# A change to a kernel

A Trainium2 kernel in raw Bass. Each change is traced through the code before it is run; then its result is given, and at the end why.

## The inputs

From the reference program:

~~~python
kernel_name = 'mk_vit_tower_d1_tok_img1024_r4_d8f67f'
~~~

The reference program's inputs, by name, type and shape:

~~~text
x: float32 [16, 3, 96, 96]
L0_tok_W: float32 [256, 768]
L0_tok_b: float32 [256]
L0_tok_class_token: float32 [1, 1, 256]
L0_tok_pos_embedding: float32 [1, 37, 256]
L0_attn_w_q: float32 [256, 256]
L0_attn_w_k: float32 [256, 256]
L0_attn_w_v: float32 [256, 256]
L0_attn_w_o: float32 [256, 256]
L0_attn_rel_emb: float32 [65, 16]
L0_ffn_gate_w: float32 [32, 256]
L0_ffn_gate_bias: float32 [32]
L0_ffn_w_gate: float32 [32, 128, 256]
L0_ffn_w_up: float32 [32, 128, 256]
L0_ffn_w_down: float32 [32, 256, 128]
L0_ffn_sh_gate: float32 [256, 256]
L0_ffn_sh_up: float32 [256, 256]
L0_ffn_sh_down: float32 [256, 256]
~~~

## The kernel

This version passes the check below. Parts that the changes do not touch are left out, as marked.

~~~python
from contextlib import ExitStack
import numpy as np
import concourse.bass as bass
from concourse import mybir
F32 = mybir.dt.float32
F32R = mybir.dt.float32r
ALU = mybir.AluOpType
ACT = mybir.ActivationFunctionType
AX_X = mybir.AxisListType.X
B, L, D = 16, 37, 256
NP = L - 1
T = B * L
KP = 768 // 128
MC = D // 128
HB = B // 2
TH = HB * L
TP = HB * NP
HD = 16
E, INTER = 32, 128
NSH = 2
G, GE, TKG, TOPK = 8, 4, 4, 8
SCALE = 2.5
NEG = -1e18
EPS = 1e-5
IPS = 4
SPH = MC * HB // IPS
NSTEP = 2 * SPH
HPM = 3
MPI = 3
HR = HPM * L
CH = MPI * IPS
PAIR = 2 * L
IW = MPI * HR
DEPTH = 4
WARM_UP, FILL = 4, 16
LAG = 2
ZW = 2 * L - 1
YW = 3 * L - 1
ROW = CH * YW + L
STEP = HR * (ROW + 1)
NE = NSH + E
QD = 5
RING = 4
WE = 3 * 2 * 128
C_BIAS = 0
C_CLS = C_BIAS + MC
C_POS = C_CLS + MC
C_COS = C_POS + MC * L
C_SIN = C_COS + L
C_QM = C_SIN + L
C_OM = C_QM + 8
C_REL = C_OM + 2
C_GW = C_REL + L
C_GB = C_GW + MC * E
C_LOW = C_GB + E
C_EPS = C_LOW + G * G
C_ONE = C_EPS + 1
C_ID = C_ONE + 128
C_ALL = C_ID + 128
def build(nc, emb, cst, rel_v, wattn, wexp, out):
    zd = nc.dram_tensor("rel_scores", (NSTEP, STEP), F32)
    yd = nc.dram_tensor("probs", (NSTEP, STEP), F32)
    cd = nc.dram_tensor("combine", (E, T), F32).ap()
    with ExitStack() as ctx:
        def sem(name):
            return ctx.enter_context(nc.semaphore(name))
        def sb(name, shape, dt=F32, scope=ctx):
            return scope.enter_context(nc.sbuf_tensor(name, shape, dt))
        ps = ctx.enter_context(nc.psum_tensor("ps", [128, 8, 512], F32))
# ... lines 70 to 84 left out
        qk = sb("qk", [128, 2, MC, TH], F32, attn)
        qksw = sb("qksw", [128, 2, MC, TH], F32, attn)
        qkc = sb("qkc", [128, 2, MC, TH], F32, attn)
        qrot = sb("qrot", [128, MC, TH], F32, attn)
        ke = sb("ke", [128, MC, B, PAIR], F32, attn)
        ve = sb("ve", [PAIR, B, D], F32, attn)
# ... lines 91 to 98 left out
        first = ExitStack()
        vt = sb("vt", [HR, 6, D], F32, first)
        first.close()
        pt = sb("pt", [PAIR, 2, IPS, IW], F32, attn)
        first = ExitStack()
        em = sb("em", [128, KP, D + 2 * TP], F32, first)
        first.close()
        qbd = sb("qbd", [128, MC, HB, IW], F32, attn)
# ... lines 107 to 116 left out
        NT = T // PAIR
# ... lines 118 to 135 left out
        wat_in = [sem(f"wat_in{m}") for m in range(4)]
        cst_in, relv_in, v_moved = sem("cst_in"), sem("relv_in"), sem("v_moved")
# ... lines 138 to 145 left out
        mean_done, d_ready, sq_ready, var_done = sem("mean_done"), sem("d_ready"), sem("sq_ready"), sem("var_done")
        sd_ready, rs_ready, xn_ready = sem("sd_ready"), sem("rs_ready"), sem("xn_ready")
        qk_done, qk_ready = sem("qk_done"), sem("qk_ready")
        v_done, v_copied = sem("v_done"), sem("v_copied")
        shuf_ready, sin_ready, cos_ready = sem("shuf_ready"), sem("sin_ready"), sem("cos_ready")
        qrot_ready, krot_ready = sem("qrot_ready"), sem("krot_ready")
        qbd_dve, qbd_act, qbd_zero = sem("qbd_dve"), sem("qbd_act"), sem("qbd_zero")
        ke_rel, zmask_ready, y_zero = sem("ke_rel"), sem("zmask_ready"), sem("y_zero")
        score_done, score_copied = sem("score_done"), sem("score_copied")
# ... lines 155 to 168 left out
        def half(t):
            return slice(t * TH, (t + 1) * TH)
        def col(a, n):
            return cs[:, a:a + n]
        ident = cs[:, C_ID:C_ID + 128]
        mean_w = cs[:, C_ONE:C_ONE + 128]
        hv = hT[:, :, :].rearrange("p m (b n) -> p m b n", n=L)
        def where(st):
            t, s, q = st // SPH, (st % SPH) // (HB // IPS), st % (HB // IPS)
            return t, s, t * HB + q * IPS
        def score_banks(st):
            return 4 + 2 * (st % 2)
        def rows(dram, width, shift, st):
            return bass.AP(dram, st * STEP, [[L * (ROW + shift), HPM], [ROW, L], [1, CH * width]])
        def shifted_rows(dram, width, shift, st, start):
            return bass.AP(dram, st * STEP + start, [[ROW + shift, HR], [width, CH], [1, L]])
        block = ctx.enter_context(nc.Block())
        @block.sync
        def _(sp):
            for c in range(0, KP, 2):
                sp.dma_start(em[:, c, 0:D + TP], emb[c][:, 0:D + TP]).then_inc(em_in[c], 16)
            sp.dma_start(wat[:, 0, :, :], wattn[:, 0, :, :]).then_inc(wat_in[0], 16)
            for c in range(0, KP, 2):
                sp.dma_start(em[:, c, D + TP:D + 2 * TP], emb[c][:, D + TP:D + 2 * TP]).then_inc(em2_in[c], 16)
            for mat in range(1, 4):
                sp.dma_start(wat[:, mat, :, :], wattn[:, mat, :, :]).then_inc(wat_in[mat], 16)
            for n in range(RING):
                sp.dma_start(wst[:, n, :], wexp[n]).then_inc(wt_in[n], 16)
            def scores_in(st):
                sp.wait_ge(z_out[st], 16)
                if st >= DEPTH:
                    sp.wait_ge(sum_ready, st - DEPTH + 1)
                sp.dma_start(rl[:, st % DEPTH, :, :], shifted_rows(zd, ZW, -1, st, L - 1)).then_inc(z_in[st], 16)
            def probs_out(st):
                sp.wait_ge(prob_ready, st + 1)
                sp.dma_start(rows(yd, YW, 1, st), yb[:, st % DEPTH, :, :].rearrange("p c k -> p (c k)")).then_inc(y_out[st], 16)
            def probs_in(st):
                sp.wait_ge(y_out[st], 16)
                sp.dma_start(yb[:, st % DEPTH, :, YW - L:YW], shifted_rows(yd, YW, 1, st, 0)).then_inc(y_in[st], 16)
            for i in range(NSTEP + 2):
                if i == 2:
                    probs_in(0)
                    sp.wait_ge(v_copied, 6)
                    for r in range(3):
                        n = (B - r + 2) // 3
                        sp.dma_start(ve[0:L, r:B:3, :], vt[r * L:(r + 1) * L, 0:n, :]).then_inc(v_moved, 16)
                if i < NSTEP:
                    scores_in(i)
                if i > 2:
                    probs_in(i - 2)
                if 1 <= i <= NSTEP:
                    probs_out(i - 1)
            def weights(n, slot):
                sp.wait_ge(whi_ready, n - RING + 1)
                sp.wait_ge(wlo_ready, n - RING + 1)
                sp.dma_start(wst[:, slot, :], wexp[n] if type(n) is int else
                             wexp[bass.ds(n, 1)].rearrange("o p w -> (o p) w")).then_inc(wt_in[slot], 16)
            def combine(n, slot):
                sp.wait_ge(act_ready, 2 * (n - RING) + 3)
                row = cd[n - NSH:n - NSH + 1, :] if type(n) is int else cd[bass.ds(n - NSH, 1), :]
                sp.dma_start(cb[:, slot, :], row.broadcast_to([128, T])).then_inc(cb_in[slot], 16)
            weights(RING, 0)
            sp.wait_ge(combT_ready, 2)
            sp.dma_start(cd, cT[:, :]).then_inc(comb_out, 16)
            sp.wait_ge(comb_out, 16)
            for n in range(NSH, RING):
                sp.dma_start(cb[:, n, :], cd[n - NSH:n - NSH + 1, :].broadcast_to([128, T])).then_inc(cb_in[n], 16)
            with sp.Fori(0, (NE - 2 - RING) // RING) as turn_of_ring:
                n0 = turn_of_ring * RING + RING
# ... lines 238 to 243 left out
            for t in range(2):
                sp.wait_ge(out_ready, MC * (t + 1))
                sp.dma_start(out.rearrange("m p t -> p m t")[:, :, half(t)], oT[:, :, half(t)]).then_inc(out_done, 16)
            sp.wait_ge(out_done, 32)
        @block.tensor
        def _(pe):
            def mean(t, bank):
                for m in range(MC):
                    mm = nc.tensor.matmul(ps[:, bank, 0:TH], mean_w, hT[:, m, half(t)],
                                          start=(m == 0), stop=(m == MC - 1))
                mm.then_inc(mean_done, 1)
            def variance(k, t, bank):
                pe.wait_ge(sq_ready, 2 * k + t + 1)
                for m in range(MC):
                    mm = nc.tensor.matmul(ps[:, bank, 0:TH], mean_w, xn[:, m, half(t)],
                                          start=(m == 0), stop=(m == MC - 1))
                mm.then_inc(var_done, 1)
            def query_key(t, mat):
                for s in range(MC):
                    for m in range(MC):
                        mm = nc.tensor.matmul(ps[:, 4 - 4 * t + 2 * mat + s, 0:TH],
                                              wat[:, mat, m, s * 128:(s + 1) * 128], dT[:, m, half(t)],
                                              start=(m == 0), stop=(m == MC - 1))
                mm.then_inc(qk_done, 1)
            def keep_clock(count, bank):
                for _ in range(count):
                    nc.tensor.matmul(ps[:, bank, 0:256], idle[:, 0:128], idle[:, :], start=True, stop=True)
            def embed(t, arrived, chunks):
                for c in chunks:
                    pe.wait_ge(arrived[c], 16)
                    if t == 0:
                        keep_clock(2, 0)
                    for m in range(MC):
                        mm = nc.tensor.matmul(ps[:, 4 + 2 * t + m, 0:TP], em[:, c, m * 128:(m + 1) * 128],
                                              em[:, c, D + t * TP:D + (t + 1) * TP],
                                              start=(c == 0), stop=(c == KP - 1))
                        if c == KP - 1:
                            mm.then_inc(proj_done, 1)
            pe.wait_ge(idle_ready, 1)
            keep_clock(WARM_UP, 0)
# ... lines 284 to 286 left out
            pe.wait_ge(h_ready, 2 * MC)
            mean(0, 0)
            embed(1, em2_in, range(2, 4))
            pe.wait_ge(wat_in[0], 16)
            pe.wait_ge(d_ready, 1)
            query_key(0, 0)
            variance(0, 0, 2)
            embed(1, em2_in, range(4, KP))
            pe.wait_ge(h_ready, 3 * MC)
            mean(1, 1)
            pe.wait_ge(wat_in[1], 16)
            query_key(0, 1)
            variance(0, 1, 3)
            pe.wait_ge(sd_ready, 2)
            query_key(1, 0)
            query_key(1, 1)
            def values():
                pe.wait_ge(wat_in[2], 16)
                pe.wait_ge(xn_ready, 2)
                pe.wait_ge(qk_ready, 4)
                for i in range(6):
                    n = min(HR, T - i * HR)
                    for m in range(MC):
                        mm = nc.tensor.matmul(ps[0:n, i // 2, (i % 2) * D:(i % 2 + 1) * D],
                                              xn[:, m, i * HR:i * HR + n], wat[:, 2, m, :],
                                              start=(m == 0), stop=(m == MC - 1))
                    if i % 2:
                        mm.then_inc(v_done, 1)
            def scores_wait(st):
                t, s, b0 = where(st)
                if st == 0:
                    pe.wait_ge(ke_rel, MC)
                    pe.wait_ge(qk_ready, 2)
                    pe.wait_ge(qbd_zero, 1)
                if st % SPH == 0:
                    pe.wait_ge(krot_ready, t + 1)
                if st % (HB // IPS) == 0:
                    pe.wait_ge(qbd_dve, QD * (MC * t + s + 1))
                    pe.wait_ge(qbd_act, (8 - QD) * (MC * t + s + 1))
                if st >= 2:
                    pe.wait_ge(score_copied, 2 * (st - 1))
            def scores_image(st, i):
                    t, s, b0 = where(st)
                    for m in range(MPI):
                        c = i * MPI + m
                        mm = nc.tensor.matmul(
                            ps[0:HR, score_banks(st) + c // 6, (c % 6) * PAIR:(c % 6 + 1) * PAIR],
                            qbd[:, s, b0 % HB + i, m * HR:(m + 1) * HR], ke[:, s, b0 + i, :],
                            start=True, stop=True)
                    if i == IPS - 1:
                        mm.then_inc(score_done, 1)
            def turn_wait(st):
                pe.wait_ge(y_in[st], 16)
                if st == 0:
                    pe.wait_ge(v_copied, 6)
            def turn_image(st, i):
                    u = st * IPS + i
                    if u >= 2:
                        pe.wait_ge(pt_odd if u % 2 else pt_even, u // 2)
                    for m in range(MPI):
                        mm = nc.tensor.transpose(ps[0:PAIR, u % 2, m * HR:(m + 1) * HR],
                                                 yb[:, st % DEPTH, i * MPI + m, L - 1:YW], ident[0:HR, 0:HR])
                    mm.then_inc(tr_done, 1)
            def context_wait(st):
                pe.wait_ge(pt_even, 2 * (st + 1))
                pe.wait_ge(pt_odd, 2 * (st + 1))
                if st == 0:
                    pe.wait_ge(relv_in, 16)
                    pe.wait_ge(v_moved, 48)
                if st >= 2:
                    pe.wait_ge(ctx_ready, st - 1)
            def context_image(st, i):
                    t, s, b0 = where(st)
                    for j in range(4):
                        mm = nc.tensor.matmul(ps[32 * j:32 * j + 32, 2 + st % 2, i * PAIR:(i + 1) * PAIR],
                                              ve[:, b0 + i, s * 128 + 32 * j:s * 128 + 32 * j + 32],
                                              pt[:, st % 2, i, j * PAIR:(j + 1) * PAIR], start=True, stop=True)
                    if i == IPS - 1:
                        mm.then_inc(ctx_done, 1)
            def project(t, bank):
                pe.wait_ge(ctx_ready, SPH * (t + 1))
                pe.wait_ge(wat_in[3], 16)
                for m in range(MC):
                    for s in range(MC):
                        mm = nc.tensor.matmul(ps[:, bank + m, 0:TH], wat[:, 3, s, m * 128:(m + 1) * 128],
                                              ctxT[:, s, half(t)], start=(s == 0), stop=(s == MC - 1))
                    mm.then_inc(wo_done, 1)
            for i in range(NSTEP + DEPTH + 1):
                if i == DEPTH + SPH + 1:
                    pe.wait_ge(score_copied, 2 * NSTEP)
                    project(0, 4)
                if i == DEPTH + SPH + 2:
                    pe.wait_ge(h2_ready, MC)
                    mean(0, 6)
                if i == DEPTH + SPH + 3:
                    variance(1, 0, 7)
                if i < NSTEP:
                    scores_wait(i)
                if 0 <= i - DEPTH < NSTEP:
                    turn_wait(i - DEPTH)
                if 0 <= i - DEPTH - 1 < NSTEP:
                    context_wait(i - DEPTH - 1)
                for k in range(IPS):
                    if 0 <= i - DEPTH < NSTEP:
                        turn_image(i - DEPTH, k)
                    if i < NSTEP:
                        scores_image(i, k)
                    if 0 <= i - DEPTH - 1 < NSTEP:
                        context_image(i - DEPTH - 1, k)
                if i == 1:
                    values()
                if i == DEPTH - 1:
                    keep_clock(FILL, 3)
            def gate_up(n, slot, t, pair_free):
                if t == 0:
                    pe.wait_ge(whi_ready, n + 1)
                    pe.wait_ge(wlo_ready, n + 1)
                if pair_free is not None:
                    pe.wait_ge(gu_ready, pair_free)
                for mat, done in ((0, gate_done), (1, up_done)):
                    k = 0
                    for m in range(MC):
                        a = (2 * mat + m) * 128
                        for w, x in ((whi, xhi), (whi, xlo), (wlo, xhi)):
                            mm = nc.tensor.matmul(ps[:, 2 * t + mat, 0:TH], w[:, slot, a:a + 128],
                                                  x[:, m, half(t)], start=(k == 0), stop=(k == 3 * MC - 1))
                            k += 1
                    mm.then_inc(done, 1)
            def down(u, slot, r, t, start=False, stop=False):
                pe.wait_ge(ahi_ready, u + 1)
                pe.wait_ge(alo_ready, u + 1)
                for m in range(MC):
                    a = (4 + m) * 128
                    for k, (w, x) in enumerate(((whi, ahi), (whi, alo), (wlo, ahi))):
                        mm = nc.tensor.matmul(ps[:, 4 + 2 * t + m, 0:TH], w[:, slot, a:a + 128], x[:, r, :],
                                              start=(start and k == 0), stop=(stop and k == 2),
                                              skip_group_check=True)
                mm.then_inc(down_done, 1)
            def logits(t):
                pe.wait_ge(xn_ready, 2 + t + 1)
                for i in range(NT // 2 * t, NT // 2 * (t + 1)):
                    for m in range(MC):
                        mm = nc.tensor.matmul(ps[0:PAIR, 7, i * E:(i + 1) * E], xn[:, m, i * PAIR:(i + 1) * PAIR],
                                              cs[:, C_GW + m * E:C_GW + (m + 1) * E],
                                              start=(m == 0), stop=(m == MC - 1))
                mm.then_inc(logit_done, 1)
            pe.wait_ge(xhi_ready, 1)
            pe.wait_ge(xlo_ready, 1)
# ... lines 435 to 467 left out
            def expert(n, slot):
                for t in range(2):
                    gate_up(n, slot, t, 2 * n + t - 1)
                    down(2 * (n - 2) + t, (slot - 2) % RING, (2 * slot + t) % RING, t)
# ... lines 472 to 481 left out
        def _(dve):
            nc.vector.memset(idle[:, :], 0.0).then_inc(idle_ready, 1)
            dve.wait_ge(cst_in, 16)
            for m in range(MC):
                nc.vector.tensor_tensor(hv[:, m, :, 0], col(C_CLS + m, 1).broadcast_to([128, B]),
                                        col(C_POS + m * L, 1).broadcast_to([128, B]), ALU.add).then_inc(h_ready, 1)
            def centre(k, t, bank):
                dve.wait_ge(mean_done, 2 * k + t + 1)
                nc.vector.tensor_tensor(dT[:, :, half(t)], hT[:, :, half(t)],
                                        ps[:, bank, 0:TH].unsqueeze(1).broadcast_to([128, MC, TH]),
                                        ALU.subtract).then_inc(d_ready, 1)
            def deviation(k, t):
                dve.wait_ge(sd_ready, 2 * k + t + 1)
                nc.vector.reciprocal(rs[:, half(t)], sd[:, half(t)]).then_inc(rs_ready, 1)
                dve.wait_ge(rs_ready, 2 * k + t + 1)
            def embed(t):
                for m in range(MC):
                    dve.wait_ge(proj_done, 2 * t + m + 1)
                    nc.vector.scalar_tensor_tensor(
                        out=hv[:, m, t * HB:(t + 1) * HB, 1:L],
                        in0=ps[:, 4 + 2 * t + m, 0:TP].rearrange("p (b n) -> p b n", n=NP),
                        scalar=col(C_BIAS + m, 1),
                        in1=cs[:, C_POS + m * L + 1:C_POS + (m + 1) * L].unsqueeze(1).broadcast_to([128, HB, NP]),
                        op0=ALU.add, op1=ALU.add).then_inc(h_ready, 1)
            for t in range(2):
                embed(t)
                centre(0, t, t)
            swap = [i ^ 1 for i in range(32)]
            def rotate(t):
                deviation(0, t)
                if t == 1:
                    dve.wait_ge(cos_ready, 1)
                for mat in range(2):
                    dve.wait_ge(qk_done, 2 * t + mat + 1)
                    nc.vector.tensor_tensor(qk[:, mat, :, :], ps[:, 4 - 4 * t + 2 * mat:6 - 4 * t + 2 * mat, 0:TH],
                                            rs[:, half(t)].unsqueeze(1).broadcast_to([128, MC, TH]),
                                            ALU.mult).then_inc(qk_ready, 1)
                dve.wait_ge(qk_ready, 2 * t + 2)
                nc.vector.stream_shuffle(qksw[:, :, :, :], qk[:, :, :, :], swap).then_inc(shuf_ready, 1)
                dve.wait_ge(shuf_ready, t + 1)
                v = qksw[:, :, :, :].rearrange("p a s (b n) -> p (a s b) n", n=L)
                nc.vector.tensor_tensor(v, v, col(C_SIN, L).unsqueeze(1).broadcast_to([128, 4 * HB, L]),
                                        ALU.mult).then_inc(sin_ready, 1)
                dve.wait_ge(sin_ready, t + 1)
                dve.wait_ge(cos_ready, t + 1)
                if t == 1:
                    dve.wait_ge(qbd_act, (8 - QD) * MC)
                nc.vector.tensor_tensor(qrot[:, :, :], qksw[:, 0, :, :], qkc[:, 0, :, :],
                                        ALU.add).then_inc(qrot_ready, 1)
                nc.vector.tensor_tensor(ke[:, :, t * HB:(t + 1) * HB, 0:L],
                                        qksw[:, 1, :, :].rearrange("p s (b n) -> p s b n", n=L),
                                        qkc[:, 1, :, :].rearrange("p s (b n) -> p s b n", n=L),
                                        ALU.add).then_inc(krot_ready, 1)
            def block_diagonal(t):
                dve.wait_ge(qrot_ready, t + 1)
                for s in range(MC):
                    if t == 1:
                        dve.wait_ge(score_done, 2 * (s + 1))
                    for h in range(QD):
                        nc.vector.tensor_scalar(qbd[:, s, :, h * L:(h + 1) * L],
                                                qrot[:, s, :].rearrange("p (b n) -> p b n", n=L),
                                                col(C_QM + h, 1), None, ALU.mult).then_inc(qbd_dve, 1)
            rotate(0)
            block_diagonal(0)
            rotate(1)
            def softmax_top(st):
                x = sc[:, st % DEPTH, :, :]
                dve.wait_ge(z_in[st], 16)
                dve.wait_ge(score_copied, 2 * (st + 1))
                nc.vector.tensor_tensor(x, x, rl[:, st % DEPTH, :, :], ALU.add).then_inc(sum_ready, 1)
                dve.wait_ge(sum_ready, st + 1)
                nc.vector.tensor_reduce(st_mx[:, :], x, AX_X, ALU.max).then_inc(max_ready, 1)
                dve.wait_ge(max_ready, st + 1)
                nc.vector.tensor_tensor(x, x, st_mx[:, :].unsqueeze(2).broadcast_to([HR, CH, L]),
                                        ALU.subtract).then_inc(shift_ready, 1)
            def softmax_bottom(st):
                dve.wait_ge(exp_ready, st + 1)
                nc.vector.tensor_reduce(st_sum[:, :], sc[:, st % DEPTH, :, :], AX_X, ALU.add).then_inc(den_ready, 1)
                dve.wait_ge(den_ready, st + 1)
                if st >= DEPTH:
                    dve.wait_ge(prob_ready, st - DEPTH + 1)
                nc.vector.reciprocal(st_inv[:, st % DEPTH, :], st_sum[:, :]).then_inc(inv_ready, 1)
            def turn_copy(st, i):
                u = st * IPS + i
                dve.wait_ge(tr_done, u + 1)
                if st == 0:
                    dve.wait_ge(v_moved, 48)
                if st >= 2:
                    dve.wait_ge(ctx_done, st - 1)
                nc.vector.tensor_copy(pt[:, st % 2, i, :], ps[0:PAIR, u % 2, 0:IW]).then_inc(pt_odd, 1)
            def context_add(st):
                t, s, b0 = where(st)
                dve.wait_ge(ctx_half, st + 1)
                nc.vector.scalar_tensor_tensor(
                    out=ctxT[:, s, b0 * L:(b0 + IPS) * L].rearrange("p (i q) -> p i q", q=L),
                    in0=ps[:, 2 + st % 2, 0:IPS * PAIR].rearrange("p (i k) -> p i k", k=PAIR)[:, :, L:PAIR],
                    scalar=col(C_OM + 1, 1), in1=cth[:, st % 2, :, :],
                    op0=ALU.mult, op1=ALU.add).then_inc(ctx_ready, 1)
            def residual(t, bank):
                for m in range(MC):
                    dve.wait_ge(wo_done, 2 * t + m + 1)
                    nc.vector.tensor_tensor(hT[:, m, half(t)], hT[:, m, half(t)], ps[:, bank + m, 0:TH],
                                            ALU.add).then_inc(h2_ready, 1)
            def normalise(t):
                deviation(1, t)
                nc.vector.tensor_tensor(xn[:, :, half(t)], dT[:, :, half(t)],
                                        rs[:, half(t)].unsqueeze(1).broadcast_to([128, MC, TH]),
                                        ALU.mult).then_inc(xn_ready, 1)
            def split_x(t):
                dve.wait_ge(xhi_ready, t + 1)
                nc.vector.tensor_tensor(xlo[:, :, half(t)], xn[:, :, half(t)],
                                        xhi[:, :, half(t)].bitcast(F32), ALU.subtract).then_inc(xlo_ready, 1)
            def split_low(n, slot, slot_free=None):
                dve.wait_ge(whi_ready, n + 1)
                if slot_free is not None:
                    dve.wait_ge(down_done, slot_free)
                nc.vector.tensor_tensor(wlo[:, slot, :], wst[:, slot, :], whi[:, slot, :].bitcast(F32),
                                        ALU.subtract).then_inc(wlo_ready, 1)
            for i in range(NSTEP + DEPTH + 1):
                st_turn, st_soft, st_ctx = i - DEPTH, i - LAG, i - DEPTH - 1
                if 0 <= st_turn < NSTEP:
                    turn_copy(st_turn, 1)
                if 0 <= st_soft < NSTEP:
                    softmax_top(st_soft)
                if 0 <= st_turn < NSTEP:
                    turn_copy(st_turn, 3)
                if 0 <= st_soft < NSTEP:
                    softmax_bottom(st_soft)
                if i == 3:
                    block_diagonal(1)
                if 2 <= i <= NSH + 2:
                    split_low(i - 2, i - 2)
                if i == DEPTH + SPH + 1:
                    residual(0, 4)
                if i == DEPTH + SPH + 2:
                    centre(1, 0, 6)
                if 0 <= st_ctx < NSTEP:
                    context_add(st_ctx)
                if i == DEPTH + SPH + 3:
                    normalise(0)
                    split_x(0)
            def gate_times_up(u, t, r, ring_free=None):
                dve.wait_ge(silu_ready, u + 1)
                dve.wait_ge(up_done, u + 1)
                if ring_free is not None:
                    dve.wait_ge(act_ready, ring_free)
                nc.vector.tensor_tensor(gu[:, r, :], sg[:, t, :], ps[:, 2 * t + 1, 0:TH],
                                        ALU.mult).then_inc(gu_ready, 1)
            def act_low(u, r, ring_free=None):
                dve.wait_ge(ahi_ready, u + 1)
                if ring_free is not None:
                    dve.wait_ge(down_done, ring_free)
                nc.vector.tensor_tensor(alo[:, r, :], ac[:, r, :], ahi[:, r, :].bitcast(F32),
                                        ALU.subtract).then_inc(alo_ready, 1)
            count = [0]
            def routed(ins):
                count[0] += 1
                ins.then_inc(route, 1)
                dve.wait_ge(route, count[0])
            def route_groups():
                dve.wait_ge(sig_ready, 1)
                routed(nc.vector.tensor_tensor(g_sc[:, :, :], g_s[:, :, :],
                                               cs[0:PAIR, C_GB:C_GB + E].unsqueeze(1).broadcast_to([PAIR, NT, E]),
                                               ALU.add))
                q = g_sc[:, :, :].rearrange("p t (g e) -> p (t g) e", e=GE)
                nc.vector.tensor_tensor(g_pair[:, :, 0:3], q[:, :, 0:3], q[:, :, 1:4], ALU.add)
                nc.vector.tensor_tensor(g_pair[:, :, 3:5], q[:, :, 0:2], q[:, :, 2:4], ALU.add)
                routed(nc.vector.tensor_tensor(g_pair[:, :, 5:6], q[:, :, 0:1], q[:, :, 3:4], ALU.add))
                routed(nc.vector.tensor_reduce(g_gs[:, :, :].rearrange("p t g -> p (t g)"), g_pair[:, :, :],
                                               AX_X, ALU.max))
# ... lines 652 to 666 left out
            def route_top():
                for i in range(NT):
                    ins = nc.vector.max(g_top[:, i, :], g_mk[:, i, :])
                routed(ins)
                for i in range(NT):
                    ins = nc.vector.match_replace(g_rep[:, i, :], g_top[:, i, :], g_mk[:, i, :], -3e38)
                routed(ins)
            def route_weights():
                routed(nc.vector.tensor_tensor(g_sel[:, :, :], g_rep[:, :, :], g_mk[:, :, :], ALU.not_equal))
                routed(nc.vector.tensor_tensor(g_w[:, :, :], g_s[:, :, :], g_sel[:, :, :], ALU.mult))
                routed(nc.vector.tensor_reduce(g_sum[:, :], g_w[:, :, :], AX_X, ALU.add))
                routed(nc.vector.tensor_scalar(g_sum[:, :], g_sum[:, :], 1e-20, None, ALU.add))
                routed(nc.vector.reciprocal(g_inv[:, :], g_sum[:, :]))
                routed(nc.vector.tensor_scalar(g_inv[:, :], g_inv[:, :], SCALE, None, ALU.mult))
                nc.vector.tensor_tensor(g_cw[:, :, :], g_w[:, :, :],
                                        g_inv[:, :].unsqueeze(2).broadcast_to([PAIR, NT, E]),
                                        ALU.mult).then_inc(comb_ready, 1)
# ... lines 684 to 707 left out
            def expert(n, slot, last):
                if not last:
                    split_low(n + 1, (slot + 1) % RING, 2 * (n + 1 - RING) + 2)
                for t in range(2):
                    u = 2 * n + t
                    gate_times_up(u, t, (2 * slot + t) % RING, u - RING + 1)
                    act_low(u - 2, (2 * slot + 2 + t) % RING, u - 2 - RING + 1)
# ... lines 715 to 729 left out
        def _(act):
# ... lines 731 to 733 left out
            for c in range(1, KP, 2):
                act.dma_start(em[:, c, D + TP:D + 2 * TP], emb[c][:, D + TP:D + 2 * TP]).then_inc(em2_in[c], 16)
            act.dma_start(ve[L:PAIR, :, :], rel_v.unsqueeze(1).broadcast_to([L, B, D])).then_inc(relv_in, 16)
            def squares(k, t):
                act.wait_ge(d_ready, 2 * k + t + 1)
                nc.scalar.activation(xn[:, :, half(t)], dT[:, :, half(t)], ACT.Square).then_inc(sq_ready, 1)
            def root(k, t, bank):
                act.wait_ge(var_done, 2 * k + t + 1)
                nc.scalar.activation(sd[:, half(t)], ps[:, bank, 0:TH], ACT.Sqrt,
                                     bias=col(C_EPS, 1)).then_inc(sd_ready, 1)
            def load_table(k, function):
                nc.scalar.activation(warm[:, k:k + 1], col(C_EPS, 1), function).then_inc(warm_done, 1)
            act.wait_ge(cst_in, 16)
            load_table(0, ACT.Sqrt)
            for t in range(2):
                squares(0, t)
                root(0, t, 2 + t)
            load_table(1, ACT.Exp)
            def block_diagonal(t):
                act.wait_ge(qrot_ready, t + 1)
                for s in range(MC):
                    if t == 1:
                        act.wait_ge(score_done, 2 * (s + 1))
                    for h in range(QD, 8):
                        nc.scalar.activation(qbd[:, s, :, h * L:(h + 1) * L],
                                             qrot[:, s, :].rearrange("p (b n) -> p b n", n=L), ACT.Copy,
                                             scale=col(C_QM + h, 1)).then_inc(qbd_act, 1)
            def copy_scores(st):
                act.wait_ge(score_done, st + 1)
                if st >= DEPTH:
                    act.wait_ge(prob_ready, st - DEPTH + 1)
                    act.wait_ge(z_out[st - DEPTH], 16)
                src = ps[0:HR, score_banks(st):score_banks(st) + 2, 0:6 * PAIR].rearrange(
                    "p a (c k) -> p a c k", k=PAIR)
                for dst, k in ((zb, L), (sc, 0)):
                    nc.scalar.copy(dst[:, st % DEPTH, :, 0:L].rearrange("p (a c) k -> p a c k", a=2),
                                   src[:, :, :, k:k + L]).then_inc(score_copied, 1)
                    if dst is zb:
                        if st == 0:
                            act.wait_ge(zmask_ready, 1)
                        act.wait_ge(score_copied, 2 * st + 1)
                        act.dma_start(rows(zd, ZW, -1, st),
                                      zb[:, st % DEPTH, :, :].rearrange("p c k -> p (c k)")).then_inc(z_out[st], 16)
            def exponent(st):
                act.wait_ge(shift_ready, st + 1)
                nc.scalar.activation(sc[:, st % DEPTH, :, :], sc[:, st % DEPTH, :, :], ACT.Exp).then_inc(exp_ready, 1)
            def turn_copy(st, i):
                u = st * IPS + i
                act.wait_ge(tr_done, u + 1)
                if st == 0:
                    act.wait_ge(v_moved, 48)
                if st >= 2:
                    act.wait_ge(ctx_done, st - 1)
                nc.scalar.copy(pt[:, st % 2, i, :], ps[0:PAIR, u % 2, 0:IW]).then_inc(pt_even, 1)
            def context_half(st):
                act.wait_ge(ctx_done, st + 1)
                if st >= 2:
                    act.wait_ge(ctx_ready, st - 1)
                nc.scalar.activation(cth[:, st % 2, :, :],
                                     ps[:, 2 + st % 2, 0:IPS * PAIR].rearrange(
                                         "p (i k) -> p i k", k=PAIR)[:, :, 0:L],
                                     ACT.Copy, scale=col(C_OM, 1)).then_inc(ctx_half, 1)
            def split_x(t):
                act.wait_ge(xn_ready, 2 + t + 1)
                nc.scalar.copy(xhi[:, :, half(t)], xn[:, :, half(t)]).then_inc(xhi_ready, 1)
            def split_high(n, slot, slot_free=None):
                act.wait_ge(wt_in[slot], 4 * (n - slot) + 16)
                if slot_free is not None:
                    act.wait_ge(down_done, slot_free)
                nc.scalar.copy(whi[:, slot, :], wst[:, slot, :]).then_inc(whi_ready, 1)
            block_diagonal(0)
            for i in range(NSTEP + DEPTH + 1):
                st_turn, st_soft, st_ctx = i - DEPTH, i - LAG, i - DEPTH - 1
                if 0 <= st_turn < NSTEP:
                    turn_copy(st_turn, 0)
                if 0 <= st_soft < NSTEP:
                    exponent(st_soft)
                if 0 <= st_turn < NSTEP:
                    turn_copy(st_turn, 2)
                if i == 2:
                    for k in range(6):
                        n = min(HR, T - k * HR)
                        act.wait_ge(v_done, k // 2 + 1)
                        nc.scalar.copy(vt[0:n, k, :], ps[0:n, k // 2, (k % 2) * D:(k % 2 + 1) * D]).then_inc(v_copied, 1)
                if i == 3:
                    block_diagonal(1)
                if i < NSTEP:
                    copy_scores(i)
                if 2 <= i <= NSH + 2:
                    split_high(i - 2, i - 2)
                if i == DEPTH + SPH + 2:
                    squares(1, 0)
                if 0 <= st_ctx < NSTEP:
                    context_half(st_ctx)
                if i == DEPTH + SPH + 3:
                    root(1, 0, 7)
                    split_x(0)
            def silu(u, t, sg_free=None):
                act.wait_ge(gate_done, u + 1)
                if sg_free is not None:
                    act.wait_ge(gu_ready, sg_free)
                nc.scalar.activation(sg[:, t, :], ps[:, 2 * t, 0:TH], ACT.Silu).then_inc(silu_ready, 1)
            def act_high(u, r, ring_free=None):
                act.wait_ge(act_ready, u + 1)
                if ring_free is not None:
                    act.wait_ge(down_done, ring_free)
                nc.scalar.copy(ahi[:, r, :], ac[:, r, :]).then_inc(ahi_ready, 1)
            split_high(3, 3)
            silu(0, 0)
# ... lines 843 to 861 left out
            for i in range(2):
                nc.scalar.copy(cT[:, half(i)], ps[0:E, i, 0:TH]).then_inc(combT_ready, 1)
            split_high(RING, 0, 4)
            silu(7, 1, 7)
            for t in range(2):
                act_high(2 * NSH + t, t, t + 1)
            def expert(n, slot, last):
                if not last:
                    split_high(n + 1, (slot + 1) % RING, 2 * (n + 1 - RING) + 2)
                for t in range(2):
                    u = 2 * n + t
                    silu(u, t, u - 1)
                    act_high(u - 2, (2 * slot + 2 + t) % RING, u - 2 - RING + 1)
# ... lines 875 to 893 left out
            def cosine(t):
                pool.wait_ge(qk_ready, 2 * t + 2)
                if t == 1:
                    pool.wait_ge(krot_ready, 1)
                nc.gpsimd.tensor_tensor(
                    qkc[:, :, :, :].rearrange("p a s (b n) -> p (a s b) n", n=L),
                    qk[:, :, :, :].rearrange("p a s (b n) -> p (a s b) n", n=L),
                    col(C_COS, L).unsqueeze(1).broadcast_to([128, 4 * HB, L]), ALU.mult).then_inc(cos_ready, 1)
# ... lines 902 to 921 left out
            def weigh(u, r, slot, t, ring_free=None, made=None):
                made = u if made is None else made
                pool.wait_ge(gu_ready, made + 1)
                if ring_free is not None:
                    pool.wait_ge(ahi_ready, ring_free)
                    pool.wait_ge(alo_ready, ring_free)
                nc.gpsimd.tensor_tensor(ac[:, r, :], gu[:, r if type(made) is not int else made % RING, :], cb[:, slot, half(t)],
                                        ALU.mult).then_inc(act_ready, 1)
# ... lines 930 to 955 left out
    first = (np.arange(128) % 32 < HD).astype(np.float32)
# ... lines 957 to 961 left out
def kernel(x, L0_tok_W, L0_tok_b, L0_tok_class_token, L0_tok_pos_embedding, L0_attn_w_q, L0_attn_w_k, L0_attn_w_v,
# ... lines 963 to 967 left out
    P = 16
# ... lines 969 to 973 left out
    rel_v = np.ascontiguousarray(np.tile(rel, (1, D // HD)))
    cos, sin, heads, pair, low = tables()
    def cols(v):
        return v.reshape(-1, MC, 128).transpose(2, 1, 0).reshape(128, -1)
    const = np.ascontiguousarray(np.concatenate([
        cols(a(L0_tok_b)), cols(a(L0_tok_class_token)), cols(a(L0_tok_pos_embedding)[0]), cos, sin,
        heads, pair, np.tile(rel.T, (128 // HD, 1)), cols(a(L0_ffn_gate_w)),
# ... lines 981 to 984 left out
    def side(w):
        return w.reshape(-1, INTER, MC, 128).transpose(0, 3, 2, 1).reshape(-1, 128, D)
# ... lines 987 to 993 left out
    aps = [nc.dram_tensor(n, v.shape, F32, kind="ExternalInput").ap() for n, v in arrays.items()]
    aps.append(nc.dram_tensor("out", (MC, 128, T), F32, kind="ExternalOutput").ap())
# ... lines 996 to 999 left out
~~~

## The check

Each version is built for the chip and then run in the instruction-level simulator with its race detector on. The run must end, and the outputs must be finite and agree with the reference within bounds. A version can fail by a data race, a semaphore race, a deadlock, NaN or inf, wrong values, a read of memory that it has not written, or a refusal by the build. The simulator fills memory that was never written with NaN and refuses most reads of bytes that still belong to an earlier tile.

## Change 1, to the kernel above

~~~diff
--- before.py
+++ after.py
@@ -176,6 +176,7 @@
         def where(st):
             t, s, q = st // SPH, (st % SPH) // (HB // IPS), st % (HB // IPS)
             return t, s, t * HB + q * IPS
+        QK_BANKS = ((4, 2), (6, 0))
         def score_banks(st):
             return 4 + 2 * (st % 2)
         def rows(dram, width, shift, st):
@@ -259,9 +260,10 @@
                                           start=(m == 0), stop=(m == MC - 1))
                 mm.then_inc(var_done, 1)
             def query_key(t, mat):
+                bank = QK_BANKS[t][mat]
                 for s in range(MC):
                     for m in range(MC):
-                        mm = nc.tensor.matmul(ps[:, 4 - 4 * t + 2 * mat + s, 0:TH],
+                        mm = nc.tensor.matmul(ps[:, bank + s, 0:TH],
                                               wat[:, mat, m, s * 128:(s + 1) * 128], dT[:, m, half(t)],
                                               start=(m == 0), stop=(m == MC - 1))
                 mm.then_inc(qk_done, 1)
@@ -271,8 +273,6 @@
             def embed(t, arrived, chunks):
                 for c in chunks:
                     pe.wait_ge(arrived[c], 16)
-                    if t == 0:
-                        keep_clock(2, 0)
                     for m in range(MC):
                         mm = nc.tensor.matmul(ps[:, 4 + 2 * t + m, 0:TP], em[:, c, m * 128:(m + 1) * 128],
                                               em[:, c, D + t * TP:D + (t + 1) * TP],
@@ -290,15 +290,16 @@
             pe.wait_ge(wat_in[0], 16)
             pe.wait_ge(d_ready, 1)
             query_key(0, 0)
-            variance(0, 0, 2)
+            variance(0, 0, 0)
+            pe.wait_ge(wat_in[1], 16)
+            query_key(0, 1)
             embed(1, em2_in, range(4, KP))
             pe.wait_ge(h_ready, 3 * MC)
             mean(1, 1)
-            pe.wait_ge(wat_in[1], 16)
-            query_key(0, 1)
-            variance(0, 1, 3)
+            pe.wait_ge(d_ready, 2)
+            query_key(1, 0)
+            variance(0, 1, 1)
             pe.wait_ge(sd_ready, 2)
-            query_key(1, 0)
             query_key(1, 1)
             def values():
                 pe.wait_ge(wat_in[2], 16)
@@ -316,8 +317,10 @@
                 t, s, b0 = where(st)
                 if st == 0:
                     pe.wait_ge(ke_rel, MC)
-                    pe.wait_ge(qk_ready, 2)
+                    pe.wait_ge(qk_ready, 1)
                     pe.wait_ge(qbd_zero, 1)
+                if st == 1:
+                    pe.wait_ge(qk_ready, 3)
                 if st % SPH == 0:
                     pe.wait_ge(krot_ready, t + 1)
                 if st % (HB // IPS) == 0:
@@ -372,9 +375,6 @@
                                               ctxT[:, s, half(t)], start=(s == 0), stop=(s == MC - 1))
                     mm.then_inc(wo_done, 1)
             for i in range(NSTEP + DEPTH + 1):
-                if i == DEPTH + SPH + 1:
-                    pe.wait_ge(score_copied, 2 * NSTEP)
-                    project(0, 4)
                 if i == DEPTH + SPH + 2:
                     pe.wait_ge(h2_ready, MC)
                     mean(0, 6)
@@ -389,13 +389,15 @@
                 for k in range(IPS):
                     if 0 <= i - DEPTH < NSTEP:
                         turn_image(i - DEPTH, k)
+                    if i == DEPTH + SPH + 1 and k == 1:
+                        pe.wait_ge(score_copied, 2 * NSTEP)
+                        project(0, 4)
                     if i < NSTEP:
                         scores_image(i, k)
                     if 0 <= i - DEPTH - 1 < NSTEP:
                         context_image(i - DEPTH - 1, k)
-                if i == 1:
+                if i == DEPTH - 1:
                     values()
-                if i == DEPTH - 1:
                     keep_clock(FILL, 3)
             def gate_up(n, slot, t, pair_free):
                 if t == 0:
@@ -503,25 +505,26 @@
                         scalar=col(C_BIAS + m, 1),
                         in1=cs[:, C_POS + m * L + 1:C_POS + (m + 1) * L].unsqueeze(1).broadcast_to([128, HB, NP]),
                         op0=ALU.add, op1=ALU.add).then_inc(h_ready, 1)
-            for t in range(2):
-                embed(t)
-                centre(0, t, t)
+            embed(0)
+            centre(0, 0, 0)
             swap = [i ^ 1 for i in range(32)]
-            def rotate(t):
+            def divide(t):
                 deviation(0, t)
                 if t == 1:
                     dve.wait_ge(cos_ready, 1)
                 for mat in range(2):
                     dve.wait_ge(qk_done, 2 * t + mat + 1)
-                    nc.vector.tensor_tensor(qk[:, mat, :, :], ps[:, 4 - 4 * t + 2 * mat:6 - 4 * t + 2 * mat, 0:TH],
+                    nc.vector.tensor_tensor(qk[:, mat, :, :], ps[:, QK_BANKS[t][mat]:QK_BANKS[t][mat] + 2, 0:TH],
                                             rs[:, half(t)].unsqueeze(1).broadcast_to([128, MC, TH]),
                                             ALU.mult).then_inc(qk_ready, 1)
                 dve.wait_ge(qk_ready, 2 * t + 2)
                 nc.vector.stream_shuffle(qksw[:, :, :, :], qk[:, :, :, :], swap).then_inc(shuf_ready, 1)
+            def sine(t):
                 dve.wait_ge(shuf_ready, t + 1)
                 v = qksw[:, :, :, :].rearrange("p a s (b n) -> p (a s b) n", n=L)
                 nc.vector.tensor_tensor(v, v, col(C_SIN, L).unsqueeze(1).broadcast_to([128, 4 * HB, L]),
                                         ALU.mult).then_inc(sin_ready, 1)
+            def rotated(t):
                 dve.wait_ge(sin_ready, t + 1)
                 dve.wait_ge(cos_ready, t + 1)
                 if t == 1:
@@ -532,18 +535,24 @@
                                         qksw[:, 1, :, :].rearrange("p s (b n) -> p s b n", n=L),
                                         qkc[:, 1, :, :].rearrange("p s (b n) -> p s b n", n=L),
                                         ALU.add).then_inc(krot_ready, 1)
-            def block_diagonal(t):
+            def block_diagonal(t, s):
                 dve.wait_ge(qrot_ready, t + 1)
-                for s in range(MC):
-                    if t == 1:
-                        dve.wait_ge(score_done, 2 * (s + 1))
-                    for h in range(QD):
-                        nc.vector.tensor_scalar(qbd[:, s, :, h * L:(h + 1) * L],
-                                                qrot[:, s, :].rearrange("p (b n) -> p b n", n=L),
-                                                col(C_QM + h, 1), None, ALU.mult).then_inc(qbd_dve, 1)
-            rotate(0)
-            block_diagonal(0)
-            rotate(1)
+                if t == 1:
+                    dve.wait_ge(score_done, 2 * (s + 1))
+                for h in range(QD):
+                    nc.vector.tensor_scalar(qbd[:, s, :, h * L:(h + 1) * L],
+                                            qrot[:, s, :].rearrange("p (b n) -> p b n", n=L),
+                                            col(C_QM + h, 1), None, ALU.mult).then_inc(qbd_dve, 1)
+            divide(0)
+            embed(1)
+            sine(0)
+            centre(0, 1, 1)
+            rotated(0)
+            block_diagonal(0, 0)
+            divide(1)
+            block_diagonal(0, 1)
+            sine(1)
+            rotated(1)
             def softmax_top(st):
                 x = sc[:, st % DEPTH, :, :]
                 dve.wait_ge(z_in[st], 16)
@@ -599,24 +608,30 @@
                                         ALU.subtract).then_inc(wlo_ready, 1)
             for i in range(NSTEP + DEPTH + 1):
                 st_turn, st_soft, st_ctx = i - DEPTH, i - LAG, i - DEPTH - 1
+                if i == 2:
+                    block_diagonal(1, 0)
+                first = i < DEPTH + LAG or i > NSTEP
+                if first and 0 <= st_soft < NSTEP:
+                    softmax_top(st_soft)
+                    softmax_bottom(st_soft)
+                if i == 3:
+                    block_diagonal(1, 1)
                 if 0 <= st_turn < NSTEP:
                     turn_copy(st_turn, 1)
-                if 0 <= st_soft < NSTEP:
+                if not first and 0 <= st_soft < NSTEP:
                     softmax_top(st_soft)
                 if 0 <= st_turn < NSTEP:
                     turn_copy(st_turn, 3)
-                if 0 <= st_soft < NSTEP:
+                if not first and 0 <= st_soft < NSTEP:
                     softmax_bottom(st_soft)
-                if i == 3:
-                    block_diagonal(1)
-                if 2 <= i <= NSH + 2:
-                    split_low(i - 2, i - 2)
                 if i == DEPTH + SPH + 1:
                     residual(0, 4)
                 if i == DEPTH + SPH + 2:
                     centre(1, 0, 6)
                 if 0 <= st_ctx < NSTEP:
                     context_add(st_ctx)
+                if DEPTH + SPH + 1 <= i <= DEPTH + SPH + NSH + 1:
+                    split_low(i - DEPTH - SPH - 1, i - DEPTH - SPH - 1)
                 if i == DEPTH + SPH + 3:
                     normalise(0)
                     split_x(0)
@@ -747,17 +762,16 @@
             load_table(0, ACT.Sqrt)
             for t in range(2):
                 squares(0, t)
-                root(0, t, 2 + t)
+                root(0, t, t)
             load_table(1, ACT.Exp)
-            def block_diagonal(t):
+            def block_diagonal(t, s):
                 act.wait_ge(qrot_ready, t + 1)
-                for s in range(MC):
-                    if t == 1:
-                        act.wait_ge(score_done, 2 * (s + 1))
-                    for h in range(QD, 8):
-                        nc.scalar.activation(qbd[:, s, :, h * L:(h + 1) * L],
-                                             qrot[:, s, :].rearrange("p (b n) -> p b n", n=L), ACT.Copy,
-                                             scale=col(C_QM + h, 1)).then_inc(qbd_act, 1)
+                if t == 1:
+                    act.wait_ge(score_done, 2 * (s + 1))
+                for h in range(QD, 8):
+                    nc.scalar.activation(qbd[:, s, :, h * L:(h + 1) * L],
+                                         qrot[:, s, :].rearrange("p (b n) -> p b n", n=L), ACT.Copy,
+                                         scale=col(C_QM + h, 1)).then_inc(qbd_act, 1)
             def copy_scores(st):
                 act.wait_ge(score_done, st + 1)
                 if st >= DEPTH:
@@ -801,26 +815,35 @@
                 if slot_free is not None:
                     act.wait_ge(down_done, slot_free)
                 nc.scalar.copy(whi[:, slot, :], wst[:, slot, :]).then_inc(whi_ready, 1)
-            block_diagonal(0)
+            for s in range(MC):
+                block_diagonal(0, s)
             for i in range(NSTEP + DEPTH + 1):
                 st_turn, st_soft, st_ctx = i - DEPTH, i - LAG, i - DEPTH - 1
-                if 0 <= st_turn < NSTEP:
-                    turn_copy(st_turn, 0)
-                if 0 <= st_soft < NSTEP:
-                    exponent(st_soft)
-                if 0 <= st_turn < NSTEP:
-                    turn_copy(st_turn, 2)
-                if i == 2:
+                if i < DEPTH:
+                    copy_scores(i)
+                if i == DEPTH - 1:
+                    for s in range(MC):
+                        block_diagonal(1, s)
                     for k in range(6):
                         n = min(HR, T - k * HR)
                         act.wait_ge(v_done, k // 2 + 1)
                         nc.scalar.copy(vt[0:n, k, :], ps[0:n, k // 2, (k % 2) * D:(k % 2 + 1) * D]).then_inc(v_copied, 1)
-                if i == 3:
-                    block_diagonal(1)
-                if i < NSTEP:
+                    for st in range(LAG + 2):
+                        exponent(st)
+                if DEPTH + LAG <= i <= NSTEP:
+                    turn_copy(st_turn, 0)
+                    exponent(st_soft)
+                    turn_copy(st_turn, 2)
+                else:
+                    if i > NSTEP and st_soft < NSTEP:
+                        exponent(st_soft)
+                    for k in range(0, IPS, 2):
+                        if 0 <= st_turn < NSTEP:
+                            turn_copy(st_turn, k)
+                if DEPTH <= i < NSTEP:
                     copy_scores(i)
-                if 2 <= i <= NSH + 2:
-                    split_high(i - 2, i - 2)
+                if DEPTH + SPH + 1 <= i <= DEPTH + SPH + NSH + 1:
+                    split_high(i - DEPTH - SPH - 1, i - DEPTH - SPH - 1)
                 if i == DEPTH + SPH + 2:
                     squares(1, 0)
                 if 0 <= st_ctx < NSTEP:
~~~

### Trace

1. Hunks, in the diff's order.
 - `QK_BANKS = ((4, 2), (6, 0))`: q/k products go to PSUM banks 4-5, 2-3 (t=0) and 6-7, 0-1 (t=1).
 - PE `embed` loses `keep_clock(2, 0)`.
 - PE prologue: variance moves to banks 0 and 1; `query_key(0, 1)` and `query_key(1, 0)` move earlier; a `d_ready` 2 wait is added.
 - `scores_wait`: `qk_ready` 1 at st 0, 3 at st 1.
 - PE loop: `project(0, 4)` moves inside i=9 at k=1; `values()` moves from i=1 to i=3.
 - DVE prologue: `rotate` splits into `divide`, `sine`, `rotated`; `block_diagonal` takes `s`.
 - DVE loop: top and bottom of the softmax run together while `first`; `split_low` moves to i=9..11.
 - ACT: `root` reads banks 0 and 1; `block_diagonal(1, s)`, the `vt` copies and `exponent(0..3)` are grouped at i=3; `split_high` moves to i=9..11.

2. Constants. HB = 8, IPS = 4, so SPH = 2*8/4 = 4 and NSTEP = 8; DEPTH = 4, LAG = 2; every main loop has i = 0..12.

3. Prologue banks. Does variance in bank 0 overwrite the mean before it is read? PE waits `d_ready` 1, raised by `centre(0, 0, 0)`, which read bank 0, before `variance(0, 0, 0)`. Bank 1 has `pe.wait_ge(d_ready, 2)`. `query_key(1, 1)` writes banks 0 and 1 after `sd_ready` 2, which both `root` reads raise. Banks 2-3 have no printed earlier reader. Banks 6-7 held `embed(1)`; `h_ready` 6 (2 class + 4 embed) is waited on before `mean(1, 1)`, hence before `query_key(1, 0)`. These are ordered.

4. First scores. Step 0 writes banks 4-5 after `qk_ready` 1, the DVE read of mat 0. Step 1 writes 6-7 after `qk_ready` 3, the t=1 mat 0 read. `values()` writes banks 0-2 after `qk_ready` 4, which covers the DVE reads of banks 2-3 and 0-1. Each bank's reader is awaited.

5. Does the DVE prologue come to a stop? `divide(0)` needs `qk_done` 2; PE issues `query_key(0, 1)` before the rest of `embed(1)`, and that needs no later DVE work. `embed(1)` then needs `proj_done` 4, and `centre(0, 1, 1)` needs `mean_done` 2, after `h_ready` 6. `divide(1)` needs `sd_ready` 2 and `cos_ready` 1, then `qk_done` 4. `rotated(1)` needs `qbd_act` 3*2 = 6, from ACT's `block_diagonal(0, s)` before its loop. The Pool's lines are partly left out; the printed `cosine` waits `qk_ready` and `krot_ready` 1, both raised in time. The prologue moves.

6. `qk` and `qksw` reuse: `divide(1)` waits `cos_ready` 1 before writing `qk`, and `sine(0)` has waited `shuf_ready` 1. `qksw` is rewritten by the shuffle after `rotated(0)` and several later operations on the same DVE queue, which the Trainium skill's PSUM page calls strict FIFO; right before the shuffle `divide(1)` waits `qk_ready` 4, raised by DVE operations issued after `rotated(0)`, so that wait covers the reads of `rotated(0)`. No printed line gives a cross-engine writer here.

7. ACT loop, i=0..3. `copy_scores(0..3)` run first and need `score_done` 1..4. PE steps 2 and 3 need `score_copied` 2 and 4, `qbd_dve` 10 and `qbd_act` 6: all available. At i=3 ACT does `block_diagonal(1, 0)` (`score_done` 2) and `(1, 1)` (`score_done` 4), then waits `v_done` 1..3, which PE raises in `values()` at the end of its i=3. Those close. Then:
 `for st in range(LAG + 2): exponent(st)`
 which is exponent 0, 1, 2, 3, each with `act.wait_ge(shift_ready, st + 1)`. Only afterwards, at i=4, comes the else branch with `turn_copy(0, 0)` and `turn_copy(0, 2)`.

8. DVE loop. `first` is true for i < 6.
 - i=2: `block_diagonal(1, 0)`, softmax 0 top and bottom (`exp_ready` 1).
 - i=3: softmax 1, then `block_diagonal(1, 1)`.
 - i=4: softmax 2, then `turn_copy(0, 1)`, then `turn_copy(0, 3)`.
 - i=5: softmax 3, then the copies of step 1.
 So `shift_ready` 4, raised by `softmax_top(3)`, is behind both copies of step 0 on the DVE queue.

9. Can those DVE copies finish before ACT's `turn_copy(0, 0)`? `turn_copy(0, 1)` has u=1 and waits `tr_done` 2. PE at i=4 does `turn_image(0, 0)` and `(0, 1)` with no `pt` wait (u < 2), so this copy can go through and raises `pt_odd` 1. `turn_copy(0, 3)` has u=3 and waits `tr_done` 4. For u=2, PE executes
 `pe.wait_ge(pt_odd if u % 2 else pt_even, u // 2)`
 as `pt_even` >= 1. The printed line that raises `pt_even` is ACT's `turn_copy`, whose first trip is `turn_copy(0, 0)`.

10. The chain closes on itself. ACT `exponent(3)` waits `shift_ready` 4; DVE's `softmax_top(3)` stands behind `turn_copy(0, 3)`, waiting for `tr_done` 4; PE's `turn_image(0, 3)` stands behind `turn_image(0, 2)`, waiting for `pt_even` 1; ACT's `turn_copy(0, 0)` stands behind `exponent(3)`. Could another engine raise `pt_even` or `shift_ready`? GpSimd cannot access PSUM, as the Trainium skill's PSUM page states, so it cannot do the copy; no printed line of another engine increments either. In the old order ACT did `turn_copy(0, 0)`, `exponent(2)`, `turn_copy(0, 2)` at i=4, matching DVE's order, so no such cycle existed there.

11. Does SP stop earlier? At i=1 `probs_out(0)` waits `prob_ready` 1, needing exponent 0, which follows `copy_scores(3)`; none of that depends on `scores_in(2)`. At i=2 `v_copied` 6 precedes the exponents on ACT. `scores_in(2)` and `(3)` follow in turn. SP reaches the point where the cycle forms.

12. Remaining places. `split_high` and `split_low` cover n = 0..2 at i=9..11, before `split_high(3, 3)`. `project(0, 4)` at i=9, k=1 writes banks 4-5 after `score_copied` 16; its `ctx_ready` 4 comes from context steps 0..3, issued by PE at i=5..8. Nothing there fails first by the printed lines.

13. Weighing: the bank moves and early waits are ordered. The four-link cycle between ACT, DVE and PE at step 0's transposes holds on every schedule, because each queue is taken in program order at its waits. The forecast is a hang with `exponent(3)`, `turn_copy(0, 3)` and `turn_image(0, 2)` blocked.

Verdict before the run: it deadlocks (chance of passing: 3 in 100).

### Result

The version deadlocked.

~~~text
DeadlockException: Deadlock detected!
simulate(): machine quiescent with 42 timeline(s) still parked — deadlock:
  core 0 I-1420: parked on SemWait { wait: SyncWait { sync_type: semaphore, id: 194, ant_name: Some("tr_done"), wait_mode: sem_ge_imm, wait_value: Some(4), wait_reg: None }, receive_overhead_ns: 11 }
  core 0 I-1960: parked on SemWait { wait: SyncWait { sync_type: semaphore, id: 189, ant_name: Some("shift_ready"), wait_mode: sem_ge_imm, wait_value: Some(4), wait_reg: None }, receive_overhead_ns: 8 }
  core 0 I-2343: parked on SemWait { wait: SyncWait { sync_type: semaphore, id: 192, ant_name: Some("inv_ready"), wait_mode: sem_ge_imm, wait_value: Some(4), wait_reg: None }, receive_overhead_ns: 35 }
  core 0 I-421: parked on SemWait { wait: SyncWait { sync_type: semaphore, id: 195, ant_name: Some("pt_even"), wait_mode: sem_ge_imm, wait_value: Some(1), wait_reg: None }, receive_overhead_ns: 29 }
[cut]
~~~

## Trying a fix

Steps 7 to 10 found this: `shift_ready` 4 is ACT's `exponent(3)`, `tr_done` 4 is DVE's `turn_copy(0, 3)`, and `pt_even` 1 is PE's third transpose. The `inv_ready` 4 wait is likely Pool's; the list is cut. ACT must take `exponent(3)` after step 0's copies, as DVE does.

~~~diff
--- before.py
+++ after.py
@@ -829,5 +829,5 @@
                         act.wait_ge(v_done, k // 2 + 1)
                         nc.scalar.copy(vt[0:n, k, :], ps[0:n, k // 2, (k % 2) * D:(k % 2 + 1) * D]).then_inc(v_copied, 1)
-                    for st in range(LAG + 2):
+                    for st in range(LAG + 1):
                         exponent(st)
                 if DEPTH + LAG <= i <= NSTEP:
@@ -836,5 +836,5 @@
                     turn_copy(st_turn, 2)
                 else:
-                    if i > NSTEP and st_soft < NSTEP:
+                    if (i == DEPTH + 1 or i > NSTEP) and st_soft < NSTEP:
                         exponent(st_soft)
                     for k in range(0, IPS, 2):
~~~

ACT now runs exponents 0 to 2 at i=3, both copies of step 0 at i=4, and `exponent(3)` before step 1's copies at i=5, in step with DVE. Every exponent still runs once. `copy_scores(4)` now precedes `exponent(3)`, but it needs only `prob_ready` 1. The later turns follow through the printed waits to i=12. What remains is a race that the hang hid, or a left-out Pool line, so a pass is likely but not sure. Chance of passing: 82 in 100.

The patched version passed the check.

The pass confirms that the patch cures the cycle; it was not run on a chip. It gives up `exponent(3)` in ACT's batch. "must" is too strong: DVE could take `softmax_top(3)` before step 0's copies. `copy_scores(4)` does not need "only `prob_ready` 1": it also waits for `score_done` 5 and `z_out[0]` 16. "third transpose" is `turn_image(0, 2)`, the third image. Pool's part in `inv_ready` was a guess.

## Why change 1 failed

The rule comes from the code: each queue stops in program order at its own wait, so two engines that feed each other have to take their shared steps in compatible orders. The old kernel was protected on ACT because `exponent(3)` came at i=5, after both copies of step 0. A chip would hang too. The Trainium skill's page on debugging hangs lists an unsatisfiable set of semaphore waits as a cause.

The trace in hindsight. Steps 7 to 10 decided it and hold, by setting ACT's four exponents against DVE's i=4 and i=5.

Step 2 is false in one detail: SP's main loop is `range(NSTEP + 2)`, so it has i = 0..9, and only the loops of PE, DVE and ACT have i = 0..12. Nothing in the verdict rests on that.

Step 5 left Pool's partly hidden work open, and step 11 relied on a raiser of `prob_ready` that is not printed. The park at `shift_ready` 4 shows that ACT got past `exponent(2)`, so the prologue and the first score transfers did not stop it. Step 10 could say only that no printed line of another engine raises `pt_even` or `shift_ready`; the message agrees that no left-out line did so in time. The patched version passed with the bank moves and early waits in place, which agrees with steps 3, 4 and 12, though no run tested those hunks alone.

To carry over. When a change batches steps of one engine, list the peer engines' queues for the same steps, and check that no batched wait is raised only behind work that needs something the batching engine does after the batch.
